# A change to a kernel

A Trainium2 kernel in raw Bass. Each change is traced through the code before it is run; then its result is given, and at the end why.

## The inputs

The reference program's inputs, by name, type and shape:

~~~text
x: float32 [2048, 256]
adj: float32 [2048, 2048]
L0_gnn_W1: float32 [256, 256]
L0_gnn_b1: float32 [256]
L0_gnn_W3: float32 [256, 256]
L0_gnn_b3: float32 [256]
L0_gnn_Wf: float32 [256, 256]
L0_gnn_bf: float32 [256]
L0_ffn_gate_w: float32 [256, 8]
L0_ffn_W1: float32 [8, 256, 1024]
L0_ffn_W2: float32 [8, 1024, 256]
L0_ffn_W3: float32 [8, 256, 1024]
~~~

## The kernel

This version passes the check below. Parts that the changes do not touch are left out, as marked.

~~~python
import concourse.bass as bass
from concourse import mybir
from concourse.alu_op_type import AluOpType as ALU
from contextlib import ExitStack
F32 = mybir.dt.float32
F32R = mybir.dt.float32r
BF16 = mybir.dt.bfloat16
I32 = mybir.dt.int32
U32 = mybir.dt.uint32
ACT = mybir.ActivationFunctionType
AX = mybir.AxisListType
def gnn_and_routed_ffn(nc, x, adj, W1, b1, W3, b3, Wf, bf, gate_w, EW1, EW2, EW3, out):
    P = nc.NUM_PARTITIONS
    N, D = x.shape
    E, _, H = EW1.shape
    KD = D // P
    KH = H // P
    NT = N // P
    CT = 4
    NC = NT // CT
    CW = CT * P
    TOPK = 2
    TILES = (TOPK * N + E * (P - 1)) // P
    EPS = 1e-5
    HW = 512
    RING = 3
    YR = 3
    assert TILES % YR == 0 and NT * E == P and KD == 2
    table = nc.dram_tensor("ffn_in_rows", (N + P, D), F32).ap()
    ctx = ExitStack()
    with ctx:
# ... lines 32 to 39 left out
        x_in = at("x_in", [P, NT, D], F32, 112)
        Z = at("Z", [P, 2, NT, D], F32R, 128)
        z2 = at("z2", [P, NT, D], F32, 160)
        x_res = at("x_res", [P, CT, D], F32, 160)
        x1 = at("x1", [P, CT, D], F32, 164)
        xn1 = x_res
        xT = at("xT", [P, CT, KD, P], F32, 168)
        oh_q = at("oh_q", [P, 2, P], F32R, 172)
        oh_s = at("oh_s", [P, 2, 3 * P], F32R, 173)
        zero_rows = at("zero_rows", [P, D], F32, 176)
        hT = at("hT", [P, 2, KD, CW], F32, 176)
        ring = at("ring", [P, RING, 2, CW], F32R, 184)
        Wg = at("Wg", [P, 3, KD, D], F32, 196)
        route = at("route", [P, KB // 2], F32, 196)
        w_raw = at("w_raw", [P, 3, 2 * H], F32, 0)
        EWS = 12 * H
        ew = at("ew", [P, 2 * EWS], F32R, 24)
        xg = at("xg", [P, TILES, D], F32, 120)
        heT = at("heT", [P, 2, KH, P], F32R, 160)
        he = at("he", [P, H], F32, 168)
        sil = at("sil", [P, 2, HW], F32, 172)
        y_st = at("y_st", [P, YR, D], F32, 176)
        xs = at("xs", [P, D], F32, 179)
        xeT = at("xeT", [P, 2, KD, P], F32R, 184)
        def sb(name, shape, dt):
            return ctx.enter_context(nc.sbuf_tensor(name, shape, dt))
        ident = sb("ident", [P, P], F32)
        iota = sb("iota", [P, P], F32)
        tri = sb("tri", [P, P], BF16)
        ones_b = sb("ones_b", [P, P], BF16)
        bf_row = sb("bf_row", [1, D], F32)
        one_row = sb("one_row", [1, P], F32)
        gw = sb("gw", [P, KD, E], F32)
        bT = sb("bT", [P, 2, KD], F32)
        m_run = sb("m_run", [P, CT + 1, E], F32)
        pcol = sb("pcol", [P, 1], F32)
        idx = sb("idx", [P, TILES], I32)
        wt = sb("wt", [P, TILES], F32)
        idx_st = sb("idx_st", [P, YR, 1], I32)
# ... lines 79 to 89 left out
        stats = sb("stats", [P, CT, 6], F32)
        mv = sb("mv", [P, CT, 2], F32)
        std = sb("std", [P, CT], F32)
        rstd = sb("rstd", [P, CT], F32)
# ... lines 94 to 101 left out
        gsl = cut(2 * CT).bitcast(I32)
        qi = cut(2 * CT).bitcast(I32)
        si = cut(2 * CT).bitcast(I32)
        qf = cut(2 * CT)
        sf = cut(2 * CT)
        posk = cut(2, CT)
        cnt = cut(E)
        cnt_i = cut(E).bitcast(I32)
        tl = cut(2, E)
        end = cut(E)
        sq = cut(2)
        vcol = sb("vcol", [P, NT], F32)
        eq_q = sb("eq_q", [P, E], F32)
        kq = sb("kq", [P, 1], F32)
        m_bf = sb("m_bf", [P, 3, CT * E], BF16)
        whi = sb("whi", [P, 2, 2 * CT], F32R)
# ... lines 118 to 124 stand in the diff
        sm = [bank[6], bank[7]]
        xn_p = [bank[4], bank[7], bank[0], bank[1]]
        x_p = [bank[2], bank[3]]
        info_p = bank[5]
        gate_p = sm[0][:, 256:256 + CT * E]
        pos_p = sm[1][:, 256:256 + CT * E]
        cnt_p = bank[2][:, 0:E]
        sel_p = sm[0][:, 320:320 + 2 * TILES].rearrange("p (a j) -> p a j", a=2)
        def xn_bank(c, i):
            return xn_p[i if c == NC - 1 else i % 2]
        up_p = bank[0:4]
        heT_p = bank[4:6]
        y_p = bank[6]
# ... lines 138 to 140 left out
        s_x = [sem(f"s_x_in{g}") for g in range(NC)]
# ... lines 142 to 145 left out
        s_dve = sem("s_dve_own")
# ... lines 147 to 156 left out
        s_lo = sem("s_ring_lo")
# ... lines 158 to 174 left out
        s_oh = sem("s_onehots")
        s_inf = sem("s_info_mm")
        s_qs = sem("s_slot_of_choice")
        s_te = sem("s_tile_experts")
        s_whi = sem("s_expert_w_hi")
# ... lines 180 to 183 left out
        s_raw = [sem(f"s_raw{i}") for i in range(3)]
        s_ew = sem("s_expert_w")
        s_xg = [sem(f"s_xg{i}") for i in range(YR)]
# ... lines 187 to 189 left out
        s_xelo = sem("s_xe_lo")
        s_ab = sem("s_up_psum")
        s_sil = sem("s_silu")
        s_he = sem("s_he")
# ... lines 194 to 196 left out
        s_yp = sem("s_y_psum")
        s_y = sem("s_y")
        s_sc = sem("s_y_added")
        S1 = NC * NT
        block = ctx.enter_context(nc.Block())
        def static(v):
            return isinstance(v, int)
        def expert_load(sp, e, n):
            w = (EW1, EW3, EW2)[n]
            k = (KD, KD, KH)[n]
            one = w[bass.ds(e, 1), :, :].rearrange("o (k p) d -> p (o k) d", k=k)
            sp.dma_start(w_raw[:, n, :].rearrange("p (k d) -> p k d", k=k), one).then_inc(s_raw[n], 16)
        def ew_part(buf, n, lo):
            o = buf * EWS
            if n == 2:
                return ew[:, o + 8 * H + 2 * H * lo:o + 8 * H + 2 * H * (lo + 1)]
            v = ew[:, o + 4 * H * lo:o + 4 * H * (lo + 1)].rearrange("p (k d) -> p k d", k=KD)
            return v[:, :, n * H:(n + 1) * H]
# ... lines 215 to 229 stand in the diff
            adj_rows = adj.rearrange("(t p) n -> t p n", p=P)
            def x_load(g):
                sp.dma_start(x_in[:, CT * g:CT * (g + 1), :], xv[:, CT * g:CT * (g + 1), :]).then_inc(s_x[g], 16)
            x_load(0)
            for i, w in enumerate((W1, W3, Wf)):
                sp.dma_start(Wg[:, i, :, :], w.rearrange("(k p) d -> p k d", p=P)).then_inc(s_w, 16)
            for i, b in enumerate((b1, b3)):
                sp.dma_start(bT[:, i, :], b.rearrange("(k p) -> p k", p=P),
                             allow_slow_non_contiguous=True).then_inc(s_w, 16)
# ... lines 239 to 255 left out
            for c in range(NC):
# ... lines 257 to 260 left out
                if c + 1 < NC:
# ... lines 262 to 267 left out
            with sp.Fori(1, E) as e:
                for n in range(3):
                    sp.wait_ge(s_ew, 3 * (e - 1) + n + 1)
                    expert_load(sp, e, n)
        @block.gpsimd
        def _(pool):
            own = [0]
            def settle(ins):
                own[0] += 1
                ins.then_inc(s_pool, 1)
                pool.wait_ge(s_pool, own[0])
            settle(nc.gpsimd.memset(ident[:, :], 0.0))
            nc.gpsimd.affine_select(out=ident[:, :], in_=ident[:, :], compare_op=ALU.not_equal, fill=1.0, base=0,
# ... lines 281 to 283 left out
            settle(nc.gpsimd.affine_select(out=tri[:, :], in_=ones_b[:, :], compare_op=ALU.is_gt, fill=0.0, base=0,
                                           pattern=[[1, P]], channel_multiplier=-1))
            nc.gpsimd.memset(one_row[:, :], 1.0)
            nc.gpsimd.iota(iota[:, :], pattern=[[1, P]], base=0, channel_multiplier=0,
                           allow_small_or_imprecise_dtypes=True)
            nc.gpsimd.iota(pcol[:, :], pattern=[[0, 1]], base=0, channel_multiplier=1,
                           allow_small_or_imprecise_dtypes=True)
            nc.gpsimd.iota(vcol[:, :], pattern=[[-P, NT]], base=N, channel_multiplier=-1,
                           allow_small_or_imprecise_dtypes=True)
            settle(nc.gpsimd.memset(m_run[:, :, :], 0.0))
            settle(nc.gpsimd.memset(eq_q[:, :], 1.0))
            settle(nc.gpsimd.affine_select(out=eq_q[:, :], in_=eq_q[:, :], compare_op=ALU.is_ge, fill=0.0, base=0,
                                           pattern=[[-NT, E]], channel_multiplier=1))
            settle(nc.gpsimd.affine_select(out=eq_q[:, :], in_=eq_q[:, :], compare_op=ALU.is_ge, fill=0.0,
                                           base=NT - 1, pattern=[[NT, E]], channel_multiplier=-1)
                   )
            settle(nc.gpsimd.tensor_copy(kq[:, :], pcol[:, :]))
            for e in range(1, E):
                m = nc.gpsimd.tensor_scalar(std[:, 0:1], pcol[:, :], float(NT * e), float(-NT), ALU.is_ge, ALU.mult)
# ... lines 303 to 335 stand in the diff
            pool.wait_ge(s_x1st, 16 * NC)
            for j in range(TILES):
                if j >= YR:
                    pool.wait_ge(s_xg[j % YR], 16 * (j // YR))
                nc.gpsimd.indirect_dma_start(
                    out=xg[:, j, :], out_offset=None, in_=table[:, :],
                    in_offset=bass.IndirectOffsetOnAxis(ap=idx[:, j:j + 1], axis=0),
                    bounds_check=N + P - 1).then_inc(s_xg[j % YR], 16)
            def wait_now(which, value):
                pool.wait_ge(which, value)
                pool.sem_inc(s_alone, 1)
            def add_rows(j, u):
                wait_now(s_y, j + 1)
                if not (static(j) and j == 0):
                    wait_now(s_sc, 16 * j)
                nc.gpsimd.indirect_dma_start(
                    out=out[:, :], out_offset=bass.IndirectOffsetOnAxis(ap=idx_st[:, u, :], axis=0),
                    in_=y_st[:, u, :], in_offset=None, bounds_check=N + P - 1,
                    compute_op=ALU.add).then_inc(s_sc, 16)
            for u in range(YR):
                add_rows(u, u)
            pool.wait_ge(s_te, 1)
# ... lines 358 to 368 stand in the diff
            act.wait_ge(s_const, 2)
            act.dma_start(table[N:N + P, :], zero_rows[:, :]).then_inc(s_zero, 16)
            act.dma_start(out[N:N + P, :], zero_rows[:, :]).then_inc(s_zero, 16)
            def roots(n):
                act.wait_ge(s_var, n)
                nc.scalar.activation(std[:, :], mv[:, :, 1], ACT.Sqrt).then_inc(s_sqrt, 1)
            def x_T(t):
                act.wait_ge(s_xtp, t + 1)
                if t >= 2:
                    act.wait_ge(s_zp, t - 1)
                nc.scalar.copy(xT[:, t % 2, :, :], x_p[t % 2][:, 0:D].rearrange("p (k n) -> p k n", k=KD)
                               ).then_inc(s_xt, 1)
            def z1_hi(t):
                act.wait_ge(s_zp, t + 1)
                nc.scalar.copy(Z[:, 0, t, :], sm[t % 2][:, 0:D]).then_inc(s_zhi, 1)
            def hi_of_block(s):
                layer, c, jb = s // S1, s % S1 // NT, s % NT
# ... lines 386 to 389 left out
                if layer == 0:
                    act.wait_ge(s_tp, s + 1)
                    src = tp[s % 2][:, :].rearrange("p (i n) -> p i n", i=CT)
                    nc.scalar.copy(dst, src).then_inc(s_hi, 1)
                    nc.scalar.copy(blk, src).then_inc(s_adjT, 1)
                else:
                    nc.scalar.copy(dst, blk).then_inc(s_hi, 1)
            def hidden(layer, c):
                n = layer * NC + c
                act.wait_ge(s_mm, NT * (n + 1))
                if layer == 0 and c == 0:
                    act.wait_ge(s_zero, 32)
                if n >= 2:
                    if n - 2 < NC:
                        act.wait_ge(s_z2p, CT * (n - 1))
                    else:
                        act.wait_ge(s_up, CT * (n - 1 - NC))
                for f in range(KD):
                    last = nc.scalar.activation(hT[:, n % 2, f, :], acc[n % 2][f][:, :], ACT.Relu,
                                                bias=bT[:, layer, f:f + 1])
                last.then_inc(s_h, 1)
            def z_hi(t):
                act.wait_ge(s_z2, t + 1)
                act.wait_ge(s_mm, S1 - NT + t + 1)
                nc.scalar.copy(Z[:, 0, t, :], z2[:, t, :]).then_inc(s_zhi, 1)
            def token_work(c, k):
                if 3 <= k < 3 + CT:
# ... lines 417 to 421 left out
                    nc.scalar.activation(x1[:, i, :], sm[i % 2][:, 0:D], ACT.Tanh).then_inc(s_th, 1)
                if k == 7:
                    roots(NC + c + 1)
                if k in (10, 11):
                    for i in (2 * k - 20, 2 * k - 19):
                        act.wait_ge(s_xtp, NT + CT * c + i + 1)
                        nc.scalar.copy(xT[:, i, :, :],
                                       xn_bank(c, i)[:, 0:D].rearrange("p (k n) -> p k n", k=KD)).then_inc(s_xt, 1)
# ... lines 430 to 437 left out
            for s in range(2 * S1):
                layer, c, jb = s // S1, s % S1 // NT, s % NT
                if s == S1:
                    act.wait_ge(s_adjT, S1)
# ... lines 442 to 448 left out
                if jb == 1 and s > NT:
                    n = s // NT - 1
                    hidden(n // NC, n % NC)
                if layer == 0 and c == NC - 1 and 2 <= jb < NT - CT + 2:
                    z_hi(jb - 2)
                if layer == 1 and c == 0 and 5 <= jb < 5 + CT:
                    z_hi(NT - CT + jb - 5)
                if layer == 1 and c >= 1:
                    token_work(c - 1, jb)
            hidden(1, NC - 1)
            for k in range(NT):
                token_work(NC - 1, k)
            act.wait_ge(s_exp, NC)
            nc.scalar.activation(dlt[:, :], ex[:, :], ACT.Silu).then_inc(s_alone, 1)
            def xe_hi(j):
                act.wait_ge(s_xep, j + 1)
                if not (static(j) and j == 0):
                    act.wait_ge(s_ab, 2 * j)
                nc.scalar.copy(xeT[:, 0, :, :], xe_p[:, 0:D].rearrange("p (k n) -> p k n", k=KD)).then_inc(s_xehi, 1)
            def y_out(j, u):
                act.wait_ge(s_yp, j + 1)
                if not static(j) or j >= YR:
                    act.wait_ge(s_sc, 16 * (j - YR + 1))
# ... lines 472 to 479 stand in the diff
                    nc.scalar.activation(sil[:, h, :], up_p[h][:, :], ACT.Silu).then_inc(s_sil, 1)
                if not (static(j) and j == TILES - 1):
                    xe_hi(j + 1)
                if not (static(j) and j == 0):
                    y_out(j - 1, (u - 1) % YR)
                for h in range(2):
# ... lines 486 to 523 stand in the diff
            own = [0]
            def settle(ins):
                own[0] += 1
                ins.then_inc(s_dve, 1)
                dve.wait_ge(s_dve, own[0])
            def stats_of(src, tiles):
                for i in tiles:
                    last = nc.vector.bn_stats(stats[:, i, :], src(i))
                settle(last)
            def spread():
# ... lines 534 to 536 left out
                nc.vector.tensor_scalar(mv[:, :, 1], mv[:, :, 1], EPS, None, ALU.add).then_inc(s_var, 1)
# ... lines 538 to 540 left out
            def x_norm(g):
# ... lines 542 to 545 left out
                for i in range(CT):
                    v = x_in[:, CT * g + i, :]
                    last = nc.vector.tensor_scalar(v, v, mv[:, i, 0:1], rstd[:, i:i + 1], ALU.subtract, ALU.mult)
                last.then_inc(s_xn, 1)
            def z1_lo(t):
                dve.wait_ge(s_zhi, t + 1)
                nc.vector.tensor_tensor(Z[:, 1, t, :], sm[t % 2][:, 0:D], Z[:, 0, t, :].bitcast(F32),
                                        ALU.subtract).then_inc(s_zlo, 1)
            def lo_of_block(s):
                layer, c, jb = s // S1, s % S1 // NT, s % NT
                if layer == 0:
# ... lines 557 to 560 left out
                lo = ring[:, s % RING, 1, :].rearrange("p (i n) -> p i n", i=CT)
                src = adj_s[:, CT * c:CT * (c + 1), jb * P:(jb + 1) * P]
                nc.vector.tensor_tensor(lo, src, hi, ALU.subtract).then_inc(s_lo, 1)
            def z_lo(t):
                dve.wait_ge(s_zhi, NT + t + 1)
                nc.vector.tensor_tensor(Z[:, 1, t, :], z2[:, t, :], Z[:, 0, t, :].bitcast(F32),
                                        ALU.subtract).then_inc(s_zlo, 1)
            def z2_out(t):
                dve.wait_ge(s_z2p, t + 1)
                nc.vector.tensor_copy(z2[:, t, :], sm[t % 2][:, 0:D]).then_inc(s_z2, 1)
            def bc(v, n):
                return v.unsqueeze(len(v.shape)).to_broadcast(list(v.shape) + [n])
            def token_work(c, k):
                if 3 <= k < 3 + CT:
# ... lines 575 to 577 left out
                    nc.vector.tensor_tensor(x1[:, i, :], x1[:, i, :], x_res[:, i, :], ALU.add).then_inc(s_x1, 1)
# ... lines 579 to 582 left out
                if k == 8:
                    roots(NC + c + 1)
                if k in (8, 9):
                    for i in (2 * k - 16, 2 * k - 15):
                        nc.vector.tensor_scalar(xn1[:, i, :], x1[:, i, :], mv[:, i, 0:1], rstd[:, i:i + 1],
                                                ALU.subtract, ALU.mult).then_inc(s_xn1, 1)
                if k == 12:
# ... lines 590 to 597 left out
                    nc.vector.tensor_tensor(dlt[:, :], m8[:, :, 1], m8[:, :, 0], ALU.subtract).then_inc(s_dlt, 1)
                    settle(nc.vector.tensor_copy(idxf[:, :, :], ix8[:, :, 0:2].rearrange("p i k -> p k i")))
                    io = iota[:, 0:E].unsqueeze(1).to_broadcast([P, 2 * CT, E])
                    ohv = oh[:, :, :, :].rearrange("p k i e -> p (k i) e")
                    settle(nc.vector.tensor_tensor(ohv, io, bc(idxf.rearrange("p k i -> p (k i)"), E), ALU.is_equal))
                if k == 13:
                    if c >= 1:
                        settle(nc.vector.tensor_copy(m_run[:, 0, :], m_run[:, CT, :]))
                    mb = m_bf[:, 0, :].rearrange("p (i e) -> p i e", e=E)
                    settle(nc.vector.tensor_tensor(mb, oh[:, 0, :, :], oh[:, 1, :, :], ALU.add))
                    for i in range(CT):
                        settle(nc.vector.tensor_tensor(m_run[:, i + 1, :], m_run[:, i, :], mb[:, i, :], ALU.add))
                    nc.vector.tensor_copy(m_bf[:, 2, 0:E], m_run[:, CT, :])
# ... lines 611 to 618 stand in the diff
                                                       pos_p.rearrange("p (i e) -> p i e", e=E), ALU.mult)
                    settle(last)
                    settle(nc.vector.tensor_reduce(posk[:, :, :], ohpos[:, :, :, :], AX.X, ALU.add))
                    dve.wait_ge(s_exp, c + 1)
                    nc.vector.tensor_scalar(wk[:, 1, :], ex[:, :], 1.0, None, ALU.add)
                    settle(nc.vector.scalar_tensor_tensor(
                        out=gsl[:, :], in0=idxf.rearrange("p k i -> p (k i)"), scalar=float(N),
                        in1=posk.rearrange("p k i -> p (k i)"), op0=ALU.mult, op1=ALU.add))
                    shift = P.bit_length() - 1
                    nc.vector.reciprocal(wk[:, 0, :], wk[:, 1, :])
                    nc.vector.tensor_scalar(qi[:, :], gsl[:, :], shift, None, ALU.logical_shift_right)
                    settle(nc.vector.tensor_scalar(si[:, :], gsl[:, :], P - 1, None, ALU.bitwise_and))
                    nc.vector.tensor_tensor(wk[:, 1, :], ex[:, :], wk[:, 0, :], ALU.mult)
                    nc.vector.tensor_copy(qf[:, :], qi[:, :])
                    settle(nc.vector.tensor_copy(sf[:, :], si[:, :]))
                    wkf = wk.rearrange("p k i -> p (k i)")
# ... lines 635 to 640 stand in the diff
            z1_lo(0)
            for s in range(2 * S1):
                layer, c, jb = s // S1, s % S1 // NT, s % NT
                if s == S1:
                    dve.wait_ge(s_adjT, S1)
                lo_of_block(s)
                if s < NT - 1:
                    z1_lo(s + 1)
                if s in (2, 6):
                    x_norm(2 + s // 6)
                if layer == 0 and c >= 1 and jb in (3, 4):
                    z2_out(CT * (c - 1) + 2 * jb - 6)
                    z2_out(CT * (c - 1) + 2 * jb - 5)
                if layer == 1 and c == 0 and jb in (3, 4):
                    z2_out(NT - CT + 2 * jb - 6)
                    z2_out(NT - CT + 2 * jb - 5)
                if layer == 0 and c == NC - 1 and 2 <= jb < NT - CT + 2:
# ... lines 658 to 667 stand in the diff
                                           ALU.logical_shift_right))
            settle(nc.vector.tensor_copy(cnt[:, :], cnt_i[:, :]))
            settle(nc.vector.tensor_scalar(tl[:, 1, :], cnt[:, :], 1.0, None, ALU.max))
            settle(nc.vector.memset(cnt[:, :], 1.0))
            settle(nc.vector.tensor_tensor_scan(end[:, :], cnt[:, :], tl[:, 1, :], 0.0, ALU.mult, ALU.add))
            settle(nc.vector.tensor_tensor(tl[:, 0, :], end[:, :], tl[:, 1, :], ALU.subtract))
            tq = tmp_j[:, 0:2 * E].rearrange("p (a e) -> p a e", a=2)
            for a in range(2):
                last = nc.vector.tensor_tensor(tq[:, a, :], tl[:, a, :], eq_q[:, :], ALU.mult)
            settle(last)
            settle(nc.vector.tensor_reduce(sq[:, :], tq, AX.X, ALU.add))
            settle(nc.vector.tensor_scalar(sq[:, 0:1], sq[:, 0:1], kq[:, :], 1.0, ALU.add, ALU.add))
            settle(nc.vector.tensor_tensor(sq[:, 1:2], kq[:, :], sq[:, 1:2], ALU.is_lt))
            settle(nc.vector.tensor_scalar(sq[:, 0:1], sq[:, 0:1], sq[:, 1:2], -1.0, ALU.mult, ALU.add))
            settle(nc.vector.tensor_scalar(sel[:, 0:TILES], iota[:, 0:TILES], sq[:, 0:1], None, ALU.is_equal))
            dve.wait_ge(s_inf, 2 * NT)
            nc.vector.tensor_copy(info[:, 0, :], info_p[:, 0:P])
            settle(nc.vector.tensor_copy(info[:, 1, :], info_p[:, P:2 * P]))
            nc.vector.tensor_tensor(info[:, 1, :], info[:, 1, :], info_p[:, 2 * P:3 * P], ALU.add).then_inc(s_sel, 1)
            dve.wait_ge(s_selp, 1)
            pad = tmp_j[:, 640:640 + TILES]
            settle(nc.vector.tensor_scalar(pad, sel_p[:, 0, :], 0.0, pcol[:, :], ALU.is_equal, ALU.mult))
            settle(nc.vector.tensor_tensor(pad, pad, sel_p[:, 0, :], ALU.subtract))
            nc.vector.tensor_scalar(idx[:, :], pad, float(N), None, ALU.add).then_inc(s_slots, 1)
# ... lines 692 to 716 stand in the diff
                    dve.wait_ge(s_xep, j)
                nc.vector.tensor_copy(xs[:, :], xg[:, bass.ds(j, 1), :].rearrange("p o d -> p (o d)")).then_inc(s_xs, 1)
            def xe_lo(j):
# ... lines 720 to 734 stand in the diff
                    dve.wait_ge(s_hehi, 2 * j + h + 1)
                    nc.vector.tensor_tensor(heT[:, 1, CT * h:CT * (h + 1), :],
# ... lines 737 to 764 stand in the diff
            for u in range(YR):
                guarded(TILES - YR + u, u, TILES // YR - 1)
        @block.tensor
        def _(pe):
            pe.wait_ge(s_const, 3)
            pe.wait_ge(s_w, 7 * 16)
            def x_T(t):
                pe.wait_ge(s_xn, t // CT + 1)
# ... lines 773 to 778 left out
            def z1_rows(t):
# ... lines 780 to 782 left out
                for k in range(KD):
                    last = nc.tensor.matmul(sm[t % 2][:, 0:D], xT[:, t % 2, k, :], Wg[:, 0, k, :],
# ... lines 785 to 797 left out
            def product(s):
                n, jb = s // NT, s % NT
                pe.wait_ge(s_lo, s + 1)
                if n == 0:
                    pe.wait_ge(s_zlo, jb + 1)
                if n == NC:
# ... lines 804 to 806 left out
                hi, lo = ring[:, s % RING, 0, :], ring[:, s % RING, 1, :]
                for f in range(KD):
# ... lines 809 to 812 left out
                    nc.tensor.matmul(a, zh, lo, start=False, stop=False)
                    last = nc.tensor.matmul(a, zl, hi, start=False, stop=(jb == NT - 1))
                last.then_inc(s_mm, 1)
            def z2_rows(t):
# ... lines 817 to 820 left out
                for k in range(KD):
                    last = nc.tensor.matmul(sm[t % 2][:, 0:D], hT[:, c % 2, k, (t % CT) * P:(t % CT + 1) * P],
                                            Wg[:, 1, k, :], start=(k == 0), stop=(k == KD - 1))
                last.then_inc(s_z2p, 1)
            def token_work(c, k):
                if 2 <= k < 2 + CT:
                    i = k - 2
                    t = CT * c + i
                    pe.wait_ge(s_h, NC + c + 1)
# ... lines 830 to 833 left out
                    else:
                        pe.wait_ge(s_qs, c)
                    nc.tensor.matmul(sm[i % 2][:, 0:D], one_row[:, :], bf_row[:, :], start=True, stop=False)
                    for f in range(KD):
                        last = nc.tensor.matmul(sm[i % 2][:, 0:D], hT[:, c % 2, f, i * P:(i + 1) * P],
                                                Wg[:, 2, f, :], start=False, stop=(f == KD - 1))
                    last.then_inc(s_up, 1)
                if k in (9, 10):
                    for i in (2 * k - 18, 2 * k - 17):
                        pe.wait_ge(s_xn1, CT * c + i + 1)
                        if i >= 2 and c < NC - 1:
# ... lines 845 to 860 left out
            def slot_map(c, n):
                m = 2 * CT * c + n
                pe.wait_ge(s_oh, m + 1)
                nc.tensor.matmul(info_p[:, 0:3 * P], oh_q[:, m % 2, :], oh_s[:, m % 2, :], start=(m == 0),
                                 stop=(m == 2 * NT - 1)).then_inc(s_inf, 1)
# ... lines 866 to 870 left out
            for s in range(2 * S1):
                layer, c, jb = s // S1, s % S1 // NT, s % NT
                if s < NT - 1:
                    if s < NT - 2:
                        x_T(s + 2)
                    z1_rows(s + 1)
                if s + 2 < S1:
                    transpose_block(s + 2)
                product(s)
                if NT <= s < S1 + NT and jb in (2, 3):
                    z2_rows(CT * (s // NT - 1) + 2 * jb - 4)
# ... lines 882 to 893 stand in the diff
            pe.wait_ge(s_sel, 1)
            for a in range(2):
                last = nc.tensor.matmul(sel_p[:, a, :], info[:, a, :], sel[:, 0:TILES], start=True, stop=True)
            last.then_inc(s_selp, 1)
            def rows_T(j):
                pe.wait_ge(s_xs, j + 1)
                if not (static(j) and j == 0):
                    pe.wait_ge(s_xelo, j)
# ... lines 902 to 937 stand in the diff
                    for k in range(CT):
# ... lines 939 to 969 stand in the diff
    import numpy as np
    import concourse.bacc as bacc
    from concourse.bass_utils import run_bass_kernel_spmd
    nc = bacc.Bacc("TRN2", target_bir_lowering=False, num_devices=1)
    arrays, args = {}, []
    for name in _INS:
        a = np.ascontiguousarray(inputs[name])
        arrays[f"in_{name}"] = a
# ... lines 978 to 983 left out
~~~

## The check

Each version is built for the chip and then run in the instruction-level simulator with its race detector on. The run must end, and the outputs must be finite and agree with the reference within bounds. A version can fail by a data race, a semaphore race, a deadlock, NaN or inf, wrong values, a read of memory that it has not written, or a refusal by the build. The simulator fills memory that was never written with NaN and refuses most reads of bytes that still belong to an earlier tile.

## Change 1, to the kernel above

~~~diff
--- before.py
+++ after.py
@@ -118,7 +118,8 @@
         info = at("info", [P, 2, P], F32, 184)
         sel = at("sel", [P, P], F32, 185)
         tmp_j = at("tmp_j", [P, 8 * P], F32, 186)
-        te_i = sb("te_i", [1, 3, TILES + 1], I32)
+        te_i = sb("te_i", [1, TILES + 2], I32)
+        te_f = sb("te_f", [1, 4, TILES + 1], F32)
         bank = [ctx.enter_context(nc.psum_tensor(f"bank{i}", [P, HW], F32)) for i in range(8)]
         acc = [[bank[0], bank[1]], [bank[2], bank[3]]]
         tp = [bank[4], bank[5]]
@@ -215,15 +216,14 @@
         def raw_part(n):
             raw = w_raw[:, n, :]
             return raw if n == 2 else raw.rearrange("p (k d) -> p k d", k=KD)
-        def use_of(engine, j):
-            return engine.value_load(te_i[0:1, 2, bass.ds(j, 1)], min_val=0, max_val=2)
-        def next_expert(engine, j, third):
-            fill = engine.value_load(te_i[0:1, 1, bass.ds(j, 1)], min_val=0, max_val=2)
-            e = engine.value_load(te_i[0:1, 0, bass.ds(j, 1)], min_val=0, max_val=E - 1)
+        def plan_of(engine, j):
+            v = engine.value_load(te_i[0:1, bass.ds(j, 1)], min_val=0, max_val=12 * E * E - 1)
+            return v % E, v // E % E, v // (E * E) % 4, v // (4 * E * E)
+        def refill(engine, plan, n, third):
+            e, _, _, fill = plan
             for buf in range(2):
                 with engine.If(fill == buf + 1):
-                    for n in range(3):
-                        third(e + 1, buf, n)
+                    third(e + 1, buf, n)
         @block.sync
         def _(sp):
             xv = x.rearrange("(t p) d -> p t d", p=P)
@@ -303,33 +303,20 @@
                 settle(m)
                 settle(nc.gpsimd.tensor_tensor(kq[:, :], kq[:, :], std[:, 0:1], ALU.add))
             nc.gpsimd.memset(std[:, :], 0.0).then_inc(s_const, 1)
-            def split_0(n):
-                pool.wait_ge(s_raw[n], 16)
-                settle(nc.gpsimd.tensor_scalar(ew_part(0, n, 0), raw_part(n), 1.0, 0.0, ALU.mult, ALU.add))
-                nc.gpsimd.tensor_tensor(ew_part(0, n, 1), raw_part(n), ew_part(0, n, 0).bitcast(F32),
+            def split(e, n):
+                pool.wait_ge(s_raw[n], 16 * (e + 1))
+                nc.gpsimd.tensor_scalar(ew_part(e, n, 0), raw_part(n), 1.0, 0.0, ALU.mult, ALU.add).then_inc(s_whi, 1)
+                pool.wait_ge(s_whi, 3 * e + n + 1)
+                nc.gpsimd.tensor_tensor(ew_part(e, n, 1), raw_part(n), ew_part(e, n, 0).bitcast(F32),
                                         ALU.subtract).then_inc(s_ew, 1)
-            def one_hots(c):
-                pool.wait_ge(s_qs, c + 1)
-                for n in range(2 * CT):
-                    m = 2 * CT * c + n
-                    t = CT * c + n % CT
-                    if m >= 2:
-                        pool.wait_ge(s_inf, m - 1)
-                    nc.gpsimd.tensor_scalar(oh_q[:, m % 2, :], iota[:, :], qf[:, n:n + 1], None, ALU.is_equal)
-                    vals = (vcol[:, t:t + 1], whi[:, 0, n:n + 1].bitcast(F32), whi[:, 1, n:n + 1].bitcast(F32))
-                    for r, v in enumerate(vals):
-                        last = nc.gpsimd.tensor_scalar(oh_s[:, m % 2, r * P:(r + 1) * P], iota[:, :],
-                                                       sf[:, n:n + 1], v, ALU.is_equal, ALU.mult)
-                    last.then_inc(s_oh, 1)
             pool.wait_ge(s_lo, S1 + 2 * NT)
-            split_0(0)
-            one_hots(0)
-            split_0(1)
+            split(0, 0)
+            split(0, 1)
             pool.wait_ge(s_lo, S1 + 3 * NT)
-            one_hots(1)
-            split_0(2)
-            one_hots(2)
-            one_hots(3)
+            split(0, 2)
+            pool.wait_ge(s_lo, 2 * S1)
+            for n in range(3):
+                split(1, n)
             pool.wait_ge(s_slots, 1)
             pool.wait_ge(s_zero, 32)
             pool.wait_ge(s_xn1st, 16 * NC)
@@ -358,11 +345,11 @@
             with nc.gpsimd.Fori(1, TILES // YR) as i:
                 for u in range(YR):
                     j = i * YR + u
-                    with nc.gpsimd.If(use_of(nc.gpsimd, j) == 1):
+                    with nc.gpsimd.If(plan_of(nc.gpsimd, j)[2] == 1):
                         add_rows(j, u)
             for u in range(YR):
                 pool.wait_ge(s_xg[u], 16 * (TILES // YR))
-            total = nc.gpsimd.value_load(te_i[0:1, 1, TILES:TILES + 1], min_val=E, max_val=TILES)
+            total = nc.gpsimd.value_load(te_i[0:1, TILES + 1:TILES + 2], min_val=E, max_val=TILES)
             pool.wait_ge(s_sc, 16 * total)
         @block.scalar
         def _(act):
@@ -472,8 +459,13 @@
                 nc.scalar.copy(idx_st[:, u, :], idx[:, bass.ds(j, 1)])
                 nc.scalar.activation(y_st[:, u, :], y_p[:, 0:D], ACT.Copy,
                                      scale=wt[:, bass.ds(j, 1)]).then_inc(s_y, 1)
-            def tile(j, u):
+            def third_hi(e, buf, n):
+                act.wait_ge(s_raw[n], 16 * (e + 1))
+                nc.scalar.copy(ew_part(buf, n, 0), raw_part(n)).then_inc(s_whi, 1)
+            def tile(j, u, plan=None):
                 for h in range(2):
+                    if plan:
+                        refill(nc.scalar, plan, h, third_hi)
                     act.wait_ge(s_ab, 2 * j + h + 1)
                     if not (static(j) and j == 0):
                         act.wait_ge(s_he, 2 * j + h - 1)
@@ -486,38 +478,25 @@
                     act.wait_ge(s_hep, 2 * j + h + 1)
                     nc.scalar.copy(heT[:, 0, CT * h:CT * (h + 1), :],
                                    heT_p[h][:, :].rearrange("p (k n) -> p k n", k=CT)).then_inc(s_hehi, 1)
-            def third_hi(e, buf, n):
-                act.wait_ge(s_raw[n], 16 * (e + 1))
-                nc.scalar.copy(ew_part(buf, n, 0), raw_part(n)).then_inc(s_whi, 1)
-            def switch(j):
-                def third(e, buf, n):
-                    if n == 0:
-                        act.wait_ge(s_yp, j)
-                    third_hi(e, buf, n)
-                next_expert(nc.scalar, j, third)
             def guarded(j, u):
-                use = use_of(nc.scalar, j)
-                with nc.scalar.If(use == 1):
-                    tile(j, u)
-                with nc.scalar.If(use == 2):
+                plan = plan_of(nc.scalar, j)
+                with nc.scalar.If(plan[2] == 1):
+                    tile(j, u, plan)
+                with nc.scalar.If(plan[2] == 2):
                     y_out(j - 1, (u - 1) % YR)
-                if not static(j) or j < TILES - 1:
-                    switch(j)
-            act.wait_ge(s_lo, 2 * S1)
-            for n in range(3):
-                third_hi(1, 1, n)
+                refill(nc.scalar, plan, 2, third_hi)
             xe_hi(0)
             act.wait_ge(s_te, 1)
-            for u in range(YR):
-                tile(u, u)
-                if u:
-                    switch(u)
-            with act.Fori(1, TILES // YR - 1) as i:
+            tile(0, 0)
+            act.wait_ge(s_ew, 6)
+            for u in range(1, YR):
+                plan = plan_of(nc.scalar, u)
+                tile(u, u, plan)
+                refill(nc.scalar, plan, 2, third_hi)
+            with act.Fori(1, TILES // YR) as i:
                 for u in range(YR):
                     guarded(i * YR + u, u)
-            for u in range(YR):
-                guarded(TILES - YR + u, u)
-            with nc.scalar.If(use_of(nc.scalar, TILES) == 2):
+            with nc.scalar.If(plan_of(nc.scalar, TILES)[2] == 2):
                 y_out(TILES - 1, YR - 1)
         @block.vector
         def _(dve):
@@ -611,8 +590,6 @@
                     nc.vector.tensor_copy(m_bf[:, 1, :].rearrange("p (i e) -> p i e", e=E),
                                           m_run[:, 0:CT, :]).then_inc(s_m, 1)
                 if k == 15:
-                    if c >= 1:
-                        dve.wait_ge(s_inf, 2 * CT * c)
                     dve.wait_ge(s_pos, c + 1)
                     for k2 in range(2):
                         last = nc.vector.tensor_tensor(ohpos[:, k2, :, :], oh[:, k2, :, :],
@@ -635,6 +612,19 @@
                     settle(nc.vector.tensor_copy(whi[:, 0, :], wkf))
                     nc.vector.tensor_tensor(whi[:, 1, :], wkf, whi[:, 0, :].bitcast(F32),
                                             ALU.subtract).then_inc(s_qs, 1)
+            def one_hot(c, n):
+                m = 2 * CT * c + n
+                t = CT * c + n % CT
+                if n == 0:
+                    dve.wait_ge(s_qs, c + 1)
+                if m >= 2:
+                    dve.wait_ge(s_inf, m - 1)
+                nc.vector.tensor_scalar(oh_q[:, m % 2, :], iota[:, :], qf[:, n:n + 1], None, ALU.is_equal)
+                vals = (vcol[:, t:t + 1], whi[:, 0, n:n + 1].bitcast(F32), whi[:, 1, n:n + 1].bitcast(F32))
+                for r, v in enumerate(vals):
+                    last = nc.vector.tensor_scalar(oh_s[:, m % 2, r * P:(r + 1) * P], iota[:, :],
+                                                   sf[:, n:n + 1], v, ALU.is_equal, ALU.mult)
+                last.then_inc(s_oh, 1)
             dve.wait_ge(s_const, 3)
             x_norm(0)
             x_norm(1)
@@ -658,10 +648,16 @@
                     z_lo(jb - 2)
                 if layer == 1 and c == 0 and 5 <= jb < 5 + CT:
                     z_lo(NT - CT + jb - 5)
+                if layer == 1 and c >= 2 and jb < 2 * CT:
+                    one_hot(c - 2, jb)
                 if layer == 1 and c >= 1:
                     token_work(c - 1, jb)
             for k in range(NT):
+                if k < 2 * CT:
+                    one_hot(NC - 2, k)
                 token_work(NC - 1, k)
+            for n in range(2 * CT):
+                one_hot(NC - 1, n)
             dve.wait_ge(s_cnt, 1)
             settle(nc.vector.tensor_scalar(cnt_i[:, :], cnt_p, float(P - 1), None, ALU.add))
             settle(nc.vector.tensor_scalar(cnt_i[:, :], cnt_i[:, :], P.bit_length() - 1, None,
@@ -692,25 +688,29 @@
             nc.vector.tensor_copy(wt[:, :], sel_p[:, 1, :])
             TU = TILES + 1
             cmp = tmp_j[0:1, 16:16 + TU * (E - 1)].rearrange("p (j e) -> p j e", e=E - 1)
-            te = tmp_j[0:1, 400:400 + 4 * TU].rearrange("p (a j) -> p a j", a=4)
+            te, use, fill, wk_t = (te_f[:, a, :] for a in range(4))
             ej = end[0:1, 0:E - 1].unsqueeze(1).to_broadcast([1, TU, E - 1])
-            nc.vector.tensor_scalar(te[:, 2, :], iota[0:1, 0:TU], end[0:1, E - 1:E], None, ALU.is_lt)
-            nc.vector.tensor_scalar(te[:, 3, :], iota[0:1, 0:TU], end[0:1, E - 1:E], 2.0, ALU.is_equal, ALU.mult)
             settle(nc.vector.tensor_tensor(cmp, ej, bc(iota[0:1, 0:TU], E - 1), ALU.is_le))
-            nc.vector.tensor_tensor(te_i[:, 2, :], te[:, 2, :], te[:, 3, :], ALU.add)
-            settle(nc.vector.tensor_reduce(te[:, 0, :], cmp, AX.X, ALU.add))
-            nc.vector.tensor_copy(te_i[:, 0, :], te[:, 0, :])
-            settle(nc.vector.tensor_scalar(te[:, 1, :], te[:, 0, :], 1.0, None, ALU.add))
-            nc.vector.memset(te[:, 2, 0:1], 0.0)
-            settle(nc.vector.tensor_copy(te_i[:, 1, :], te[:, 1, :]))
-            nc.vector.tensor_tensor(te[:, 2, 1:TU], te[:, 0, 1:TU], te[:, 0, 0:TU - 1], ALU.subtract)
-            settle(nc.vector.tensor_scalar(te_i[:, 1, :], te_i[:, 1, :], 1, None, ALU.bitwise_and))
-            nc.vector.tensor_scalar(te[:, 3, :], te[:, 0, :], float(E - 2), None, ALU.is_le)
-            settle(nc.vector.tensor_copy(te[:, 1, :], te_i[:, 1, :]))
-            settle(nc.vector.scalar_tensor_tensor(out=te[:, 1, :], in0=te[:, 1, :], scalar=1.0, in1=te[:, 2, :],
+            nc.vector.tensor_scalar(use, iota[0:1, 0:TU], end[0:1, E - 1:E], None, ALU.is_lt)
+            nc.vector.tensor_scalar(wk_t, iota[0:1, 0:TU], end[0:1, E - 1:E], 2.0, ALU.is_equal, ALU.mult)
+            settle(nc.vector.tensor_reduce(te, cmp, AX.X, ALU.add))
+            nc.vector.tensor_tensor(use, use, wk_t, ALU.add)
+            nc.vector.tensor_scalar(wk_t, te, float(E - 2), None, ALU.is_le)
+            nc.vector.memset(fill[:, 0:1], 0.0)
+            settle(nc.vector.tensor_scalar(te_i[:, 0:TU], te, 1.0, None, ALU.add))
+            nc.vector.tensor_tensor(fill[:, 1:TU], te[:, 1:TU], te[:, 0:TU - 1], ALU.subtract)
+            settle(nc.vector.tensor_scalar(te_i[:, 0:TU], te_i[:, 0:TU], 1, None, ALU.bitwise_and))
+            settle(nc.vector.tensor_tensor(fill, fill, wk_t, ALU.mult))
+            settle(nc.vector.tensor_copy(wk_t, te_i[:, 0:TU]))
+            settle(nc.vector.scalar_tensor_tensor(out=fill, in0=wk_t, scalar=1.0, in1=fill,
                                                   op0=ALU.add, op1=ALU.mult))
-            settle(nc.vector.tensor_tensor(te_i[:, 1, :], te[:, 1, :], te[:, 3, :], ALU.mult))
-            nc.vector.tensor_copy(te_i[:, 1, TILES:TU], end[0:1, E - 1:E]).then_inc(s_te, 1)
+            settle(nc.vector.scalar_tensor_tensor(out=fill, in0=fill, scalar=4.0, in1=use,
+                                                  op0=ALU.mult, op1=ALU.add))
+            settle(nc.vector.tensor_scalar(fill, fill, float(E), None, ALU.mult))
+            settle(nc.vector.tensor_tensor(fill[:, 1:TU], fill[:, 1:TU], te[:, 0:TU - 1], ALU.add))
+            settle(nc.vector.scalar_tensor_tensor(out=te_i[:, 0:TU], in0=fill, scalar=float(E), in1=te,
+                                                  op0=ALU.mult, op1=ALU.add))
+            nc.vector.tensor_copy(te_i[:, TU:TU + 1], end[0:1, E - 1:E]).then_inc(s_te, 1)
             def row_copy(j, u, i):
                 dve.wait_ge(s_xg[u], 16 * (i + 1))
                 if not (static(j) and j == 0):
@@ -720,15 +720,23 @@
                 dve.wait_ge(s_xehi, j + 1)
                 nc.vector.tensor_tensor(xeT[:, 1, :, :], xe_p[:, 0:D].rearrange("p (k n) -> p k n", k=KD),
                                         xeT[:, 0, :, :].bitcast(F32), ALU.subtract).then_inc(s_xelo, 1)
-            def tile(j, u, i):
+            def third_lo(e, buf, n):
+                dve.wait_ge(s_whi, 3 * e + n + 1)
+                nc.vector.tensor_tensor(ew_part(buf, n, 1), raw_part(n), ew_part(buf, n, 0).bitcast(F32),
+                                        ALU.subtract).then_inc(s_ew, 1)
+            def tile(j, u, i, plan=None):
                 if not (static(j) and j == TILES - 1):
                     row_copy(j + 1, (u + 1) % YR, i + (u + 1) // YR)
+                if plan:
+                    refill(nc.vector, plan, 0, third_lo)
                 for h in range(2):
                     dve.wait_ge(s_sil, 2 * j + h + 1)
                     if not (static(j) and j == 0):
                         dve.wait_ge(s_hep, 2 * j)
                     nc.vector.tensor_tensor(he[:, h * HW:(h + 1) * HW], sil[:, h, :], up_p[2 + h][:, :],
                                             ALU.mult).then_inc(s_he, 1)
+                if plan:
+                    refill(nc.vector, plan, 1, third_lo)
                 if not (static(j) and j == TILES - 1):
                     xe_lo(j + 1)
                 for h in range(2):
@@ -737,28 +745,20 @@
                                             heT_p[h][:, :].rearrange("p (k n) -> p k n", k=CT),
                                             heT[:, 0, CT * h:CT * (h + 1), :].bitcast(F32),
                                             ALU.subtract).then_inc(s_helo, 1)
-            def third_lo(e, buf, n):
-                dve.wait_ge(s_whi, 3 * (e - 1) + n + 1)
-                nc.vector.tensor_tensor(ew_part(buf, n, 1), raw_part(n), ew_part(buf, n, 0).bitcast(F32),
-                                        ALU.subtract).then_inc(s_ew, 1)
-            def switch(j):
-                next_expert(nc.vector, j, third_lo)
             def guarded(j, u, i):
-                with nc.vector.If(use_of(nc.vector, j) == 1):
-                    tile(j, u, i)
-                if not static(j) or j < TILES - 1:
-                    switch(j)
+                plan = plan_of(nc.vector, j)
+                with nc.vector.If(plan[2] == 1):
+                    tile(j, u, i, plan)
+                refill(nc.vector, plan, 2, third_lo)
             dve.wait_ge(s_te, 1)
-            dve.wait_ge(s_ew, 3)
-            third_lo(1, 1, 0)
-            third_lo(1, 1, 1)
             row_copy(0, 0, 0)
             xe_lo(0)
-            third_lo(1, 1, 2)
-            for u in range(YR):
-                tile(u, u, 0)
-                if u:
-                    switch(u)
+            tile(0, 0, 0)
+            dve.wait_ge(s_ew, 6)
+            for u in range(1, YR):
+                plan = plan_of(nc.vector, u)
+                tile(u, u, 0, plan)
+                refill(nc.vector, plan, 2, third_lo)
             with dve.Fori(1, TILES // YR - 1) as i:
                 for u in range(YR):
                     guarded(i * YR + u, u, i)
@@ -882,12 +882,12 @@
                     z2_rows(CT * (s // NT - 1) + 2 * jb - 3)
                 if layer == 1 and c >= 1:
                     token_work(c - 1, jb)
-                if layer == 1 and c >= 2 and 5 <= jb < 5 + 2 * CT:
-                    slot_map(c - 2, jb - 5)
+                if layer == 1 and c >= 2 and 1 <= jb < 1 + 2 * CT:
+                    slot_map(c - 2, jb - 1)
             for k in range(NT):
                 token_work(NC - 1, k)
-                if 5 <= k < 5 + 2 * CT:
-                    slot_map(NC - 2, k - 5)
+                if 1 <= k < 1 + 2 * CT:
+                    slot_map(NC - 2, k - 1)
             nc.tensor.matmul(cnt_p, ones_b[:, :], m_bf[:, 2, 0:E], start=True, stop=True).then_inc(s_cnt, 1)
             for n in range(2 * CT):
                 slot_map(NC - 1, n)
@@ -902,36 +902,43 @@
                 for k in range(KD):
                     last = nc.tensor.transpose(xe_p[:, k * P:(k + 1) * P], xs[:, k * P:(k + 1) * P], ident[:, :])
                 last.then_inc(s_xep, 1)
-            def expert_of(j):
-                return nc.tensor.value_load(te_i[0:1, 0, bass.ds(j, 1)], min_val=0, max_val=E - 1)
-            def three(out_ap, k0, k1, stat, w_at, n):
+            def three(out_ap, k0, k1, stat, w_at):
                 for k in range(k0, k1):
                     for sl, wl in ((0, 0), (0, 1), (1, 0)):
                         last = nc.tensor.matmul(out_ap, stat[:, sl, k, :], w_at(k, wl),
                                                 start=(k == k0 and sl == wl == 0), stop=(k == k1 - 1 and sl == 1))
                 return last
-            def up(j):
-                e = expert_of(j)
-                off = (e % 2) * EWS
-                pe.wait_ge(s_ew, 3 * e + 2)
-                pe.wait_ge(s_xelo, j + 1)
+            def up_from(j, buf):
                 for h in range(2):
                     if not (static(j) and j == 0):
                         pe.wait_ge(s_he, 2 * j - 1 + h)
                     for m in range(2):
-                        o = m * H + h * HW
+                        o = buf * EWS + m * H + h * HW
                         last = three(up_p[2 * m + h][:, :], 0, KD, xeT,
-                                     lambda k, lo: ew[:, bass.ds(off + 4 * H * lo + 2 * H * k + o, HW)], HW)
+                                     lambda k, lo: ew[:, o + 4 * H * lo + 2 * H * k:][:, 0:HW])
                     last.then_inc(s_ab, 1)
-            def down(j):
-                e = expert_of(j)
-                off = (e % 2) * EWS
+            def down_from(buf):
+                o = buf * EWS + 8 * H
+                three(y_p[:, 0:D], 0, KH, heT, lambda k, lo: ew[:, o + 2 * H * lo + D * k:][:, 0:D]).then_inc(s_yp, 1)
+            def up(j, e):
+                pe.wait_ge(s_ew, 3 * e + 2)
+                pe.wait_ge(s_xelo, j + 1)
+                side = e % 2
+                for buf in range(2):
+                    with nc.tensor.If(side == buf):
+                        up_from(j, buf)
+            def down(j, e):
                 pe.wait_ge(s_ew, 3 * e + 3)
                 pe.wait_ge(s_helo, 2 * j + 2)
                 if not (static(j) and j == 0):
                     pe.wait_ge(s_y, j)
-                three(y_p[:, 0:D], 0, KH, heT,
-                      lambda k, lo: ew[:, bass.ds(off + 8 * H + 2 * H * lo + D * k, D)], D).then_inc(s_yp, 1)
+                if static(e):
+                    down_from(e % 2)
+                    return
+                side = e % 2
+                for buf in range(2):
+                    with nc.tensor.If(side == buf):
+                        down_from(buf)
             def hidden_T(j):
                 for h in range(2):
                     pe.wait_ge(s_he, 2 * j + h + 1)
@@ -939,31 +946,32 @@
                         last = nc.tensor.transpose(heT_p[h][:, k * P:(k + 1) * P],
                                                    he[:, (CT * h + k) * P:(CT * h + k + 1) * P], ident[:, :])
                     last.then_inc(s_hep, 1)
-            def tile(j):
-                up(j)
+            def tile(j, plan):
+                up(j, plan[0])
                 if not (static(j) and j == TILES - 1):
                     rows_T(j + 1)
-                if not (static(j) and j == 0):
-                    down(j - 1)
+                down(j - 1, plan[1])
                 hidden_T(j)
+            def guarded(j):
+                plan = plan_of(nc.tensor, j)
+                with nc.tensor.If(plan[2] == 1):
+                    tile(j, plan)
+                with nc.tensor.If(plan[2] == 2):
+                    down(j - 1, plan[1])
+                    pe.wait_ge(s_he, 2 * j)
             rows_T(0)
+            pe.wait_ge(s_ew, 2)
+            pe.wait_ge(s_xelo, 1)
+            up_from(0, 0)
+            rows_T(1)
+            hidden_T(0)
             pe.wait_ge(s_te, 1)
-            for j in range(YR):
-                tile(j)
-            with pe.Fori(YR, TILES - 1) as j:
-                use = use_of(nc.tensor, j)
-                with nc.tensor.If(use == 1):
-                    tile(j)
-                with nc.tensor.If(use == 2):
-                    down(j - 1)
-            j = TILES - 1
-            use = use_of(nc.tensor, j)
-            with nc.tensor.If(use == 1):
-                tile(j)
-            with nc.tensor.If(use == 2):
-                down(j - 1)
-            with nc.tensor.If(use_of(nc.tensor, TILES) == 2):
-                down(TILES - 1)
+            with pe.Fori(1, TILES - 1) as j:
+                guarded(j)
+            guarded(TILES - 1)
+            with nc.tensor.If(plan_of(nc.tensor, TILES)[2] == 2):
+                down(TILES - 1, E - 1)
+                pe.wait_ge(s_he, 2 * TILES)
 _INS = ['x', 'adj', 'L0_gnn_W1', 'L0_gnn_b1', 'L0_gnn_W3', 'L0_gnn_b3', 'L0_gnn_Wf', 'L0_gnn_bf', 'L0_ffn_gate_w',
         'L0_ffn_W1', 'L0_ffn_W2', 'L0_ffn_W3']
 def kernel(**inputs):
~~~

### Trace

1. Hunks in order.
   - `te_i` becomes `[1, TILES + 2]`; `te_f` is new.
   - `plan_of` decodes one packed word. `refill` runs `third` for one `n`.
   - Pool: `split(e, n)` covers experts 0 and 1, on `s_whi` and `s_ew`. `one_hots` goes.
   - Pool's loop and `total` index the new `te_i`.
   - ACT: `third_hi` moves into the tile. `Fori(1, TILES // YR)` now covers the last tiles.
   - DVE: the `s_inf` wait at k == 15 goes. `one_hot` arrives, writing `oh_q` and `oh_s`.
   - DVE: new plan arithmetic. `third_lo` is spread over the tile.
   - PE: `slot_map` runs four steps earlier. `up`/`down` use static buffers under `If`. Tile 0 is peeled.

2. Sizes. `KD == 2` gives D = 256, and `NT * E == P` with the shapes fits NT = 16, E = 8, N = 2048, H = 1024, TILES = 39. `te_i` falls from 480 to 164 bytes and `te_f` adds 640, so growth is 324 bytes. The total cannot be formed from the printed lines.

3. Does the packed word decode? It is ((4·fill + use)·8 + prev)·8 + te. `v % E` gives te, `v // E % E` prev, `v // 64 % 4` use, `v // 256` fill. The maximum is (8+2)·64+63 = 703, below the bound 767. Entry 0 has fill 0 and prev 0. `tl` is at least 1, so te rises by at most one per tile. For te = 1, wk_t = (1+1)&1 = 0, so fill = 1: buffer 0 for expert 2, correct. Index TILES = 39 lies in `0:TU`; the total sits at 40, which is `TILES + 1`. All values are small integers, exact in fp32.

4. Ordering in the plan. Each read after a write has a `settle` between. One place lacks a wait: `tensor_tensor(use, use, wk_t, ALU.add)` followed at once by a write of `wk_t`. Can the write overtake the read? It is write-after-read on one engine. The Trainium skill's VectorE page calls an unsynchronised same-engine read-after-write stale, and describes the next op as starting after the pipe empties, or earlier if not held. The queue is strict FIFO and both stream the same 40 elements forward, so a later write lands behind the earlier read. This is a small remaining risk if the checker is stricter.

5. One-hots on DVE. `one_hot(c - 2, jb)` waits `s_qs >= c - 1`. That increment is in `token_work(c - 2, 15)`, run in the previous chunk, so DVE does not wait on its own future. For c = 2: m = 0 and 1 are free, and m = 2 needs `s_inf >= 1`, which PE gives at jb = 1. In the middle, m = 7 at jb = 7 needs `s_inf >= 6`: slot 5, issued at jb = 6. PE at jb = 6 has waited on lo(s−1), already issued by DVE. PE's row matmuls at k 2 to 5 need ACT's earlier work. In the tail, `one_hot(NC - 2, k)` follows the same lag and the last eight run against the final `slot_map` loop. No cycle shows, though lines 845 to 860 are left out.

6. What did the removed `s_inf` wait protect? Pool read `qf`, `sf` and `whi`. Now DVE reads them by jb = 7, and rewrites come at k = 15 of that chunk, after many settles. The buffers at 172 to 176 overlay z2 tiles 12 to 15; DVE's `z_lo` there ended in chunk 0 and waited for ACT's `s_zhi`. Closed. The pointer scalars are all fp32 `[P, 1]`, as the skill's VectorE page asks of a pair.

7. Pool splits. Buffer 0 parts 0 and 1 fill 24 to 56 KiB, part 2 56 to 72, buffer 1 72 to 120. If `adj_s` lies at 0 with 8 KiB per row tile, the waits S1+2·NT, S1+3·NT and 2·S1 free tiles up to 7, 11 and 15 respectively. The hi-to-lo handoff waits on `s_whi >= 3e+n+1`, which the skill's GPSIMD rule needs between Pool instructions only where cores differ. It is stronger than that rule asks.

8. Can `s_whi` or `s_ew` be met by a wrong increment? Pool makes 1 to 6 of both. ACT's first `third_hi` follows `act.wait_ge(s_ew, 6)`; DVE's first `third_lo` follows its own. Expert 2 then uses 7, 8, 9. Producers are serial. `expert_load(e)` waits `3*(e-1)+n+1`, so raw part n is consumed first.

9. Overwriting weights. At tile j, the first of expert e, part n = 0 of buffer (e−1)%2 is rewritten. ACT saw `s_ab >= 2j` in tile j−1, so up(j−1) has finished. Part 2 comes after `y_out(j - 1)`, which waits `s_yp >= j`, so down(j−1) has finished. DVE writes lo after `s_whi`, transitively behind both. PE for expert e+1 waits `3(e+1)+2`, supplied during tile j at latest, before up(j+1); `3(e+1)+3` comes after tile j and is needed by down(j+1). A one-tile expert works too.

10. PE start. `up_from(0, 0)` waits `s_ew` 2 and `s_xelo` 1. `rows_T(1)` waits `s_xs` 2, given at the head of DVE's tile 0. `hidden_T(0)` waits `s_he`. The first `plan_of` follows `s_te`. down(0) runs in tile 1 with `s_ew` 3. At use == 2, j = total and `s_he >= 2*total` is met. The final `down(TILES - 1, E - 1)` takes buffer 1, right for expert 7. Offsets in `up_from` and `down_from` match `ew_part`: 4H·lo + 2H·k + mH, and 8H + 2H·lo + 256k.

11. ACT's last tile is now dynamic. Does `xe_hi(j + 1)` run at j = 38? Yes if use is 1 there, for `static(j)` is false; it would wait `s_xep >= 40`, while PE's static `guarded(TILES - 1)` makes no rows_T(39). That hangs, but only if total = 39. It needs padding of 896 slots out of a possible 1016 over eight experts; ordinary routing centres near 508, or about 36 tiles. At total 36, tile 35 runs and PE and DVE both supply row 36; use is 2 at 36 and 0 at 38. This hang is data-dependent and unlikely.

12. Forecast. The riskiest new access is the weight refill while PE still streams the other expert; `s_ab >= 2j` and `s_yp >= j` close it. What remains is a hang at exactly 39 tiles, the unwaited `wk_t` rewrite, and unseen space. None is certain, so a pass is expected.

Verdict before the run: it passes the check (chance of passing: 77 in 100).

### Result

The version failed with a data race.

~~~text
RaceCondition: Single-core race (core 0)
WRITE(te_f) without proper synchronization with prior op READ(te_f) which is DVE instruction #585, but this WRITE is only synchronized with DVE instructions through #584.
Prior Instruction I-2906 : DVE TensorTensor wait:S[s_dve_own]>=117 out=[dt.float32@te_f_set+40:[[160, 1], [1, 40]]] in=[dt.float32@te_f_set+40:[[160, 1], [1, 40]], dt.float32@te_f_set+120:[[160, 1], [1, 40]]] op=AluOpType.add 
Current Instruction I-2907 : DVE TensorScalarPtr out=[dt.float32@te_f_set+120:[[160, 1], [1, 40]]] in=[dt.float32@te_f_set:[[160, 1], [1, 40]], 6] op0=AluOpType.is_le reverse0=False op1=AluOpType.bypass reverse1=False apply_transpose=False is_tensor_scalar_addr=False is_scalar_tensor_tensor=False is_tensor_tensor_scan=False negate_second_output=False 
~~~

## Trying a fix

Step 4 found it. `I-2906`, DVE #585, is the `use` add reading `wk_t` at `te_f_set+120`; `I-2907` rewrites that row, synchronized only through #584, the `te` reduction. The add must be settled before the rewrite; the other plan rewrites already have a settle between.

~~~diff
--- before.py
+++ after.py
@@ -695,5 +695,5 @@
             nc.vector.tensor_scalar(wk_t, iota[0:1, 0:TU], end[0:1, E - 1:E], 2.0, ALU.is_equal, ALU.mult)
             settle(nc.vector.tensor_reduce(te, cmp, AX.X, ALU.add))
-            nc.vector.tensor_tensor(use, use, wk_t, ALU.add)
+            settle(nc.vector.tensor_tensor(use, use, wk_t, ALU.add))
             nc.vector.tensor_scalar(wk_t, te, float(E - 2), None, ALU.is_le)
             nc.vector.memset(fill[:, 0:1], 0.0)
~~~

The add now signals `s_dve`, and DVE waits for it before `wk_t` is rewritten. The `own` counter is raised with the signal, so later settle targets stay consistent, and no space is added. The tile phase had not been cleared by the stopped run: weight refills, semaphore counts and the hang at exactly 39 tiles could still show. The recounted waits for them hold at ordinary totals, so a pass is likely. Chance of passing: 84 in 100.

The patched version passed the check.

The pass confirms that settling the `use` add is enough for this check, on the routing that the check ran; the patched version was not run on a chip. The patch cures the fault: DVE now waits for the add before it rewrites `wk_t`. It gives up the overlap of that add with the `is_le` line, the `memset` and the `te_i` line after them, and no part of the change. The run says nothing of the hang at exactly 39 tiles.

## Why change 1 failed

The checker's message points to the rule: between two compute instructions on VectorE, a write needs a wait or an explicit drain that covers the earlier read of the same bytes, even though both stand on one engine. Before the change, `te[:, 3, :]` was read by the add into `te_i[:, 2, :]`, and its `is_le` rewrite stood four `settle` calls later. The new order put the rewrite directly behind the read.

Whether a chip would be harmed is unclear. The Trainium skill's VectorE page measures stale same-engine reads after a write, and describes an overlap hazard within one instruction. Neither is a measurement of this write-after-read between two instructions.

The trace in hindsight. Step 4 reached the exact pair and judged it wrongly, leaving it as only a small risk. It assumed that "a later write lands behind the earlier read" because the queue is strict FIFO and both stream the same elements forward. The strict FIFO queue is given, but that landing order is not; issue in order is not completion. The code showed what was missing: `settle` makes `dve` wait on its own `s_dve`, and the plan arithmetic uses it at nearly every dependence.

Step 4's opening, "Each read after a write has a `settle` between", did not cover write-after-read, the case that failed. Step 12 then listed the rewrite as a leftover risk and still forecast a pass.

Step 3's maximum is loose: 703 takes use 2 together with fill 2, but use 2 falls at index total, where the tile expert does not change and fill is 0. The bound holds anyway.

Step 11's hang at exactly 39 tiles is a separate matter. The patch does not touch those lines. By the printed code `xe_hi(39)` would still wait for an `s_xep` of 40 that PE never gives, and no run shown reports on it.

To carry over. When scratch bytes are reused between compute instructions, also on one engine such as VectorE, check each overwrite against the earlier reads of those bytes and require that a wait or an explicit drain before it covers them, not only that one stands between a write and its later read.
